# A change to a kernel

A Trainium2 kernel in raw Bass. Each change is traced through the code before it is run; then its result is given, and at the end why.

## The inputs

From the reference program:

~~~python
kernel_name = 'mk_seq_preln_d1_jaxref_r4_6bef95'
~~~

The reference program's inputs, by name, type and shape:

~~~text
L0_attn_x: float32 [16, 512, 256]
L0_attn_Wq: float32 [256, 256]
L0_attn_bq: float32 [256]
L0_attn_Wk: float32 [256, 256]
L0_attn_bk: float32 [256]
L0_attn_Wv: float32 [256, 256]
L0_attn_bv: float32 [256]
L0_attn_Wo: float32 [256, 256]
L0_attn_bo: float32 [256]
L0_attn_J_attn: float32 [16, 16, 16]
L0_attn_lambda_attn: float32 []
L0_ffn_ln_scale: float32 [256]
L0_ffn_ln_bias: float32 [256]
L0_ffn_gate_w: float32 [8, 256]
L0_ffn_Wg: float32 [8, 256, 512]
L0_ffn_Wu: float32 [8, 256, 512]
L0_ffn_Wd: float32 [8, 512, 256]
L0_ffn_sWg: float32 [256, 512]
L0_ffn_sWu: float32 [256, 512]
L0_ffn_sWd: float32 [512, 256]
~~~

## The kernel

This version passes the check below. Parts that the changes do not touch are left out, as marked.

~~~python
import concourse.bass as bass
from concourse import mybir
from contextlib import ExitStack
F32 = mybir.dt.float32
F32R = mybir.dt.float32r
BF16 = mybir.dt.bfloat16
I32 = mybir.dt.int32
ALU = mybir.AluOpType
ACT = mybir.ActivationFunctionType
AX = mybir.AxisListType
P = 128
NB, S, D = 16, 512, 256
H, HD = 16, 16
KT = D // P
TT = S // P
NT = NB * TT
HG = 4
G = H // HG
PG = P // HD
NE, INTER = 8, 512
IT = INTER // P
EPS = 1e-5
MASK = -1e30
NSLOT = 2 * NT + NE - 1
ZR = 3
# ... lines 26 to 28 left out
MROW = STACK
# ... lines 30 to 32 left out
class Batch:
    def __init__(self, i, off):
        self.i, self.off = i, off
        self.v = off if isinstance(i, int) and i == 0 else i * 2 + off
        self.par = off % 2
        self.fixed = isinstance(i, int)
    def plus(self, k):
        return Batch(self.i, self.off + k)
    def half(self):
        return self.off // 2 if self.fixed else self.i + self.off // 2
    def at_least(self, n):
        return (not self.fixed) or self.off >= n
    def at_most(self, n):
        return (not self.fixed) or self.off <= n
# ... lines 47 to 70 left out
PER_BATCH = {"xt": 2, "k": 2, "q": 2, "qj": 2, "v": 2, "mt": G, "ot": G, "ont": 2, "out": 2}
# ... lines 72 to 76 left out
    for at, (step, pl, kind, j, rel) in enumerate(PIECES):
# ... lines 78 to 90 left out
def build(nc, x, wqT, bq, wkT, bk, wvT, bv, woT, bo, J, lam, lns, lnb, gwT, Wg, Wu, Wd, sWg, sWu, sWd, out):
# ... lines 92 to 99 left out
    with top:
        def sbt(ctx, name, shape, dt=F32):
            return ctx.enter_context(nc.sbuf_tensor(name, shape, dt))
# ... lines 103 to 113 left out
def attention_stage(nc, ctx, sbt, x_v, wqT, bq, wkT, bk, wvT, bv, woT, bo, J, lam,
                    k_parts, q_parts, x1_d, xs_d, ident, ones, mv2, eps, xs_zeroed):
    def sb(name, shape, dt=F32):
        return sbt(ctx, name, shape, dt)
    def sem(name):
        return ctx.enter_context(nc.semaphore(name))
# ... lines 120 to 136 left out
    with ExitStack() as c1:
# ... lines 138 to 152 left out
        def _(sp):
            for r in range(4):
                sp.dma_start(xs1[:, r], x_v[r]).then_inc(s_x[r], 16)
            with sp.Fori(1, NB // 4) as i:
                for r in range(4):
                    sp.wait_ge(s_st, (i - 1) * 16 + 4 * r + 4)
                    sp.nop(nofuse=True)
                    sp.dma_start(xs1[:, r], x_v[bass.ds(i * 4 + r, 1)].rearrange("o p t d -> (o p) t d")).then_inc(s_x[r], 16)
# ... lines 161 to 165 left out
        def _(act):
            for t, src in ((wq, wqT), (wk, wkT), (wv, wvT), (wo, woT)):
                act.dma_start(t[:], src.rearrange("(k p) n -> p k n", p=P)).then_inc(s_w, 16)
            for g in range(2):
                for t, src in ((bq_c, bq), (bk_c, bk)):
                    act.dma_start(t[:, g:g + 1], src[g * P:(g + 1) * P].rearrange("(p o) -> p o", o=1)).then_inc(s_w, 16)
            act.dma_start(bv_b[:], bv.rearrange("(o n) -> o n", o=1).to_broadcast([P, D])).then_inc(s_w, 16)
            act.dma_start(bo_b[:], bo.rearrange("(o n) -> o n", o=1).to_broadcast([P, D])).then_inc(s_w, 16)
# ... lines 174 to 225 left out
    xT = sb("xT", [P, KT, S])
    lin = sb("lin", [P, 2, S])
    th = sb("th", [P, 2, S])
    part = {n: sb("part_" + n, [P, 2, S], F32R) for n in ("kh", "kl", "th", "tl")}
# ... lines 230 to 242 left out
    ps_rows = [ctx.enter_context(nc.psum_tensor(f"ps_rows{r}", [P, S], F32)) for r in range(2)]
    ps_cols = [ctx.enter_context(nc.psum_tensor(f"ps_cols{r}", [P, 2, S], F32)) for r in range(2)]
    ps_o = ctx.enter_context(nc.psum_tensor("ps_o", [P, S], F32))
    ps_m = ctx.enter_context(nc.psum_tensor("ps_m", [P, S], F32))
# ... lines 247 to 256 left out
    ready = {k: sem(k + "_ready") for k in PER_BATCH}
# ... lines 258 to 276 left out
    def count(kind, j, b):
# ... lines 278 to 283 left out
    def _(pe):
        def piece(b, n, place):
            for kind, j, d, before in pieces_at(b, n, place):
                if before:
                    pe.wait_ge(taken[before[0]], count(*before))
                if kind == "xt":
                    pe.wait_ge(xn_ready, d.v + 1)
                    for t in range(TT):
                        mm = nc.tensor.transpose(ps_m[:, t * P:(t + 1) * P], xn[:, t, j * P:(j + 1) * P], ident[:])
                elif kind in ("k", "q"):
                    pe.wait_ge(taken["xt"], count("xt", 1, d))
                    w = wk if kind == "k" else wq
                    for k in range(KT):
                        mm = nc.tensor.matmul(ps_m[:], w[:, k, j * P:(j + 1) * P], xT[:, k], start=k == 0, stop=k == KT - 1)
                elif kind == "qj":
                    pe.wait_ge(kth_done, d.v * 4 + 3 + j)
                    mm = nc.tensor.matmul(ps_m[:], jb[:, j], th[:, j], start=True, stop=True)
                elif kind == "v":
                    for tt in range(2):
                        t = 2 * j + tt
                        for k in range(KT):
                            mm = nc.tensor.matmul(ps_m[:, tt * D:(tt + 1) * D], xT[:, k, t * P:(t + 1) * P], wv[:, k],
                                                  start=k == 0, stop=k == KT - 1)
                elif kind == "mt":
                    pe.wait_ge(nm_ready, d.v * G + j + 1)
                    for t in range(TT):
                        mm = nc.tensor.transpose(ps_m[:, t * P:(t + 1) * P], nm[:, t].bitcast(F32), ident[:])
                elif kind == "ot":
                    pe.wait_ge(o_taken, d.v * G + j + 1)
                    for t in range(TT):
                        mm = nc.tensor.transpose(ps_m[:, t * P:(t + 1) * P], osb[:, t * P:(t + 1) * P], ident[:])
                elif kind == "ont":
                    pe.wait_ge(taken["ot"], count("ot", G - 1, d))
                    for t in range(TT):
                        mm = nc.tensor.transpose(ps_m[:, t * P:(t + 1) * P], on[:, d.par, t, j * P:(j + 1) * P], ident[:])
                elif kind == "out":
                    pe.wait_ge(taken["ont"], count("ont", 1, d))
                    for tt in range(2):
                        t = 2 * j + tt
                        for k in range(KT):
                            mm = nc.tensor.matmul(ps_m[:, tt * D:(tt + 1) * D], onT[:, k, t * P:(t + 1) * P], wo[:, k],
                                                  start=k == 0, stop=k == KT - 1)
                mm.then_inc(ready[kind], 1)
        def rows(b, n, h):
# ... lines 328 to 331 left out
            if g != 1 and it == 0 and h == 0:
                if g == 0:
                    pe.wait_ge(stack01[d.par], (d.half() + 1) * LOADS)
# ... lines 335 to 339 left out
            bank = ps_rows[h % 2]
# ... lines 341 to 344 left out
        def cols(b, n, pair):
# ... lines 346 to 350 left out
            for e in range(2):
                hh = slot(b, g) + 2 * pair + e
                mm = nc.tensor.matmul(ps_cols[pair][:, e, jt * P:S], ks[0:MROW + 2, hh, jt * P:(jt + 1) * P],
                                      qs[0:MROW + 2, hh, jt * P:S], start=True, stop=True)
            mm.then_inc(cols_ready, 1)
        def pv(b, n):
            g, jt = n // TT, n % TT
            pe.wait_ge(sel_done, b.v * STEPS + n + 1)
            if n == 0:
                pe.wait_ge(taken["v"], count("v", 1, b))
            if jt == 0 and not (b.fixed and b.off == 0 and g == 0):
                pe.wait_ge(o_taken, b.v * G + g)
            for h in range(HG):
                mm = nc.tensor.matmul(ps_o[2 * HD * h:2 * HD * (h + 1), jt * P:S], vt[:, b.par, jt, g * HG + h],
                                      probs[:, n % 2, h, jt * P:S], start=jt == 0, stop=jt == TT - 1)
            mm.then_inc(pv_done, 1)
# ... lines 367 to 386 left out
    def _(act):
        def piece(b, n, place):
            for kind, j, d, _ in pieces_at(b, n, place):
                if kind == "xt":
                    act.wait_ge(ready[kind], count(kind, j, d))
                    nc.scalar.activation(xT[:, j], ps_m[:], ACT.Copy).then_inc(taken[kind], 1)
                elif kind in ("k", "q"):
                    c = 0 if kind == "k" else 2
                    act.wait_ge(taken[kind], count(kind, j, d))
                    if kind == "k":
                        if d.at_least(1):
                            act.wait_ge(ready["qj"], d.v * 2 + j - 1)
# ... lines 399 to 404 left out
                    nc.scalar.activation(part["kh"][:, j], lin[:, j], ACT.Copy).then_inc(hi_done, 1)
                    if kind == "k":
# ... lines 407 to 409 left out
                        nc.scalar.activation(part["th"][:, j], th[:, j], ACT.Copy).then_inc(thi_done, 1)
                elif kind == "qj":
                    act.wait_ge(ready[kind], count(kind, j, d))
                    act.wait_ge(tan_out[j], d.v * 64 + 32)
                    nc.scalar.activation(part["th"][:, j], ps_m[:], ACT.Copy).then_inc(thi_done, 1)
                elif kind == "mt":
                    act.wait_ge(ready[kind], count(kind, j, d))
                    if j > 0 or d.at_least(1):
                        act.wait_ge(mrow_loaded, (d.v * G + j) * 16 * HG)
                    nc.scalar.activation(mT[0:2 * HG], ps_m[0:2 * HG], ACT.Copy).then_inc(taken[kind], 1)
                elif kind == "ont":
                    act.wait_ge(ready[kind], count(kind, j, d))
                    nc.scalar.activation(onT[:, j], ps_m[:], ACT.Copy).then_inc(taken[kind], 1)
# ... lines 423 to 429 left out
        def o_copy(b, g):
            act.wait_ge(pv_done, b.v * STEPS + (g + 1) * TT)
            if g > 0 or b.at_least(1):
                act.wait_ge(ready["ot"], b.v * G + g)
            nc.scalar.activation(osb[:], ps_o[:], ACT.Copy).then_inc(o_taken, 1)
# ... lines 435 to 450 left out
    def _(dve):
# ... lines 452 to 461 left out
        def maximum(b, n, h):
# ... lines 463 to 469 left out
            if it == TT - 1 and h == HG - 1:
                dve.wait_ge(max_done, d.v * (STEPS * HG) + (g + 1) * TT * HG)
                if g > 0 or d.at_least(1):
                    dve.wait_ge(ready["mt"], d.v * G + g)
# ... lines 474 to 479 left out
        def piece(b, n, place):
            for kind, j, d, _ in pieces_at(b, n, place):
                if kind in ("xt", "mt", "ont"):
                    continue
                dve.wait_ge(ready[kind], count(kind, j, d))
# ... lines 485 to 517 left out
        def statistics(d, t):
            if t == 0 or t == 2:
                dve.wait_ge(taken["out"], count("out", t // 2, d))
            nc.vector.bn_stats(st2[:, t], xres[:, t]).then_inc(st2_ready, 1)
            if t == TT - 1:
# ... lines 523 to 528 left out
                at = d.v * TT
# ... lines 530 to 547 left out
    def _(pool):
# ... lines 549 to 570 left out
        def batch(b):
            att = b.at_least(0) and b.at_most(NB - 1)
            for n in range(STEPS):
# ... lines 574 to 577 left out
                if n == 6 and piece_exists(b, -1):
                    d = b.plus(-1)
                    pool.wait_ge(xres_loaded, (d.v + 1) * 16)
                    nc.gpsimd.tensor_tensor(xres[:], xres[:], bo_b[:].unsqueeze(1).to_broadcast([P, TT, D]), ALU.add)\
# ... lines 582 to 585 left out
    def _(sp):
        assert NSLOT == (NB - 1) * ZR * ZR
        xs_z = xs_d.rearrange("(a p s) d -> a p (s d)", p=P, s=ZR)
        def store(d, kind, j, row, done, tile, out_sem):
            dram = k_parts if kind == "k" else q_parts
            sp.wait_ge(*done)
            sp.nop(nofuse=True)
            sp.dma_start(dram[d.par, row[0], row[1], j * PG:(j + 1) * PG].rearrange("h r t -> (h r) t"), part[tile][:, j].bitcast(F32))\
                .then_inc(out_sem[j], 16)
        def store_parts(d, kind, j):
            if kind == "k" and j == 0 and d.at_least(2):
                sp.wait_ge(stack23[1], (d.v - 1) * LOADS)
                sp.nop(nofuse=True)
# ... lines 599 to 602 left out
            if kind in ("k", "qj"):
                n = d.v * 4 + (0 if kind == "k" else 2) + j + 1
                store(d, kind, j, (0, 1), (thi_done, n), "th", tan_out)
                store(d, kind, j, (1, 1), (tlo_done, d.v * 2 + j + 1) if kind == "k" else (taken["qj"], count("qj", j, d)),
                      "tl", tan_out)
        def load_stack(d, g, groups, stack, dram, pair, done, sides=(0, 1)):
            for a, part_no in enumerate(pair):
# ... lines 610 to 615 left out
        def load_keys01(d):
            for j in range(2):
                sp.wait_ge(lin_out[j], d.v * 64 + 32)
                sp.nop(nofuse=True)
                sp.wait_ge(tan_out[j], d.v * 64 + 32)
                sp.nop(nofuse=True)
            if d.at_least(2):
                sp.wait_ge(cols_ready, (d.v - 1) * STEPS * 2)
                sp.nop(nofuse=True)
            load_stack(d, 0, 2, ks, k_parts, KEY_PARTS, stack01[d.par])
        def load_queries01(d, side):
            for j in range(2):
                sp.wait_ge((lin_out, tan_out)[side][j], (d.v + 1) * 64)
                sp.nop(nofuse=True)
            load_stack(d, 0, 2, qs, q_parts, QUERY_PARTS, stack01[d.par], (side,))
        def load_group(d, g):
            if d.at_least(1):
                sp.wait_ge(cols_ready, ((d.v - 1) * STEPS + (g + 1) * TT) * 2)
                sp.nop(nofuse=True)
            load_stack(d, g, 1, ks, k_parts, KEY_PARTS, stack23[g - 2])
            load_stack(d, g, 1, qs, q_parts, QUERY_PARTS, stack23[g - 2])
        def max_rows(d, g):
            sp.wait_ge(taken["mt"], d.v * G + g + 1)
            sp.nop(nofuse=True)
            for h in range(HG):
                sp.dma_start(qs[MROW:MROW + 2, slot(d, g) + h].bitcast(F32), mT[2 * h:2 * h + 2, :].bitcast(F32)).then_inc(mrow_loaded, 16)
        def x_of(view, d):
            return view[d.off] if d.fixed else view[bass.ds(d.v, 1)].rearrange("o p t e -> (o p) t e")
        def batch(b):
            for n in range(STEPS):
                if n == 3 and b.plus(2).at_most(NB - 1):
                    sp.wait_ge(ready["xt"], (b.v + 2) * 2)
                    sp.nop(nofuse=True)
                    sp.dma_start(xn[:], x_of(x_v, b.plus(2))).then_inc(x_loaded, 16)
                if n == 0 and b.at_least(0) and b.at_most(NB - 1):
                    load_group(b, 3)
                for place in range(2):
                    for kind, j, d, _ in pieces_at(b, n, place):
# ... lines 654 to 662 left out
                        elif kind == "out":
                            sp.wait_ge(taken["out"], count("out", j, d))
                            sp.nop(nofuse=True)
                            sp.dma_start(x_of(x1_d, d)[:, 2 * j:2 * j + 2], xres[:, 2 * j:2 * j + 2]).then_inc(x1_stored[j], 16)
                if n == 12 and b.plus(1).at_most(NB - 1):
                    load_group(b.plus(1), 2)
                if n in (9, 10, 11) and b.at_least(0) and b.at_most(NB - 2):
                    at = b.v * ZR + n - 9
                    dest = xs_z[at] if b.fixed else xs_z[bass.ds(at, 1)].rearrange("o p n -> (o p) n")
                    sp.dma_start(dest, zrows[:]).then_inc(xs_zeroed, 16)
                if n == 15 and b.at_least(0) and b.at_most(NB - 1):
                    if b.at_least(1):
                        sp.wait_ge(x1_stored[0], b.v * 16)
                        sp.nop(nofuse=True)
                        sp.wait_ge(x1_stored[1], b.v * 16)
                        sp.nop(nofuse=True)
                        sp.wait_ge(st2_ready, b.v * TT)
                        sp.nop(nofuse=True)
                    sp.dma_start(xres[:], x_of(x_v, b)).then_inc(xres_loaded, 16)
        sp.dma_start(xn[:], x_of(x_v, Batch(0, 0))).then_inc(x_loaded, 16)
# ... lines 683 to 685 left out
        sp.wait_ge(xs_zeroed, NSLOT // ZR * 16)
def moe_stages(nc, ctx, sbt, lns, lnb, gwT, Wg, Wu, Wd, sWg, sWu, sWd, out,
# ... lines 688 to 690 left out
    slot_e = sbt(ctx, "slot_e", [1, NSLOT], I32)
    rstd2 = sbt(ctx, "rstd2", [P, NT])
    shared_weights = (sWg, sWu, sWd)
    with ExitStack() as c:
        xall = sbt(c, "xall", [P, NT, D])
        with ExitStack() as c1:
            rr = sbt(c1, "rr", [P, NT])
            logits = sbt(c1, "logits", [P, NT, NE])
            gws = sbt(c1, "gws", [P, KT, NE])
            gwb = sbt(c1, "gwb", [P, KT, NE])
# ... lines 701 to 706 left out
    with ExitStack() as c:
        expert_stage(nc, c, sbt, Wg, Wu, Wd, xs_d, yo_d, ident, slot_e)
    with ExitStack() as c:
        combine_stage(nc, c, sbt, shared_weights, x1_d, yo_d, ys_d, out, ident, mv2, rstd2, pos, wgt)
def gate_stage(nc, ctx, sbt, lns, lnb, gwT, x1_d, ident, mv2, eps, rstd2, rr, logits, gws, gwb):
    def sb(name, shape, dt=F32):
        return sbt(ctx, name, shape, dt)
    def sem(name):
        return ctx.enter_context(nc.semaphore(name))
# ... lines 716 to 718 left out
    gw = sb("gw", [P, KT, NE])
    v3 = sb("v3", [P, NT])
    x1 = sb("x1g", [P, RING, TT, D])
    xT = sb("x1gT", [P, 2, KT, S])
    ps_t = [ctx.enter_context(nc.psum_tensor(f"ps_gt{r}", [P, S], F32)) for r in range(4)]
    ps_l = [ctx.enter_context(nc.psum_tensor(f"ps_gl{r}", [P, TT, NE], F32)) for r in range(2)]
    w_loaded = sem("wg_loaded")
# ... lines 726 to 741 left out
    def _(sp):
        for t, src in ((gw, gwT),):
            sp.dma_start(t[:], src.rearrange("(k p) n -> p k n", p=P)).then_inc(w_loaded, 16)
        for k in range(KT):
            for t, src in ((sc, lns), (bi, lnb)):
                sp.dma_start(t[:, k:k + 1], src[k * P:(k + 1) * P].rearrange("(p o) -> p o", o=1)).then_inc(w_loaded, 16)
        def step(i, r):
            if isinstance(i, int):
                sp.dma_start(x1[:, r], x1_d[r]).then_inc(x_loaded[r], 16)
            else:
                sp.wait_ge(turned, (i * RING + r - RING + 1) * KT)
                sp.nop(nofuse=True)
                sp.dma_start(x1[:, r], x1_d[bass.ds(i * RING + r, 1)].rearrange("o p t d -> (o p) t d")).then_inc(x_loaded[r], 16)
        over_fours(sp, step)
    @block.tensor
    def _(pe):
        def step(i, r):
# ... lines 759 to 761 left out
            for k in range(KT):
                bank = KT * (r % 2) + k
                if later or r >= 2:
                    pe.wait_ge(turned_taken, (b - 2) * KT + k + 1)
                for t in range(TT):
                    mm = nc.tensor.transpose(ps_t[bank][:, t * P:(t + 1) * P], x1[:, r, t, k * P:(k + 1) * P], ident[:])
                mm.then_inc(turned, 1)
            if later or r >= 1:
                products(b - 1, (r - 1) % 2, later or r >= 3)
        def products(b, par, later):
# ... lines 772 to 774 left out
            for t in range(TT):
                for k in range(KT):
                    mm = nc.tensor.matmul(ps_l[par][:, t], xT[:, par, k, t * P:(t + 1) * P], gws[:, k],
                                          start=k == 0, stop=k == KT - 1)
            mm.then_inc(lg_ready, 1)
# ... lines 780 to 783 left out
    def _(act):
        nc.scalar.activation(rstd2[:], mv2[:, :, 1], ACT.Sqrt, bias=eps[:, 0:1]).then_inc(root, 1)
        def step(i, r):
            b = i * RING + r
            for k in range(KT):
# ... lines 789 to 791 left out
                nc.scalar.activation(xT[:, r % 2, k], ps_t[KT * (r % 2) + k][:], ACT.Copy).then_inc(turned_taken, 1)
# ... lines 793 to 796 left out
    def _(dve):
        dve.wait_ge(w_loaded, 16 * 5)
# ... lines 799 to 807 left out
        def step(i, r):
            b = i * RING + r
            dve.wait_ge(lg_ready, b + 1)
            o = logits[:, b * TT:(b + 1) * TT] if isinstance(i, int) else logits[:, bass.ds(b * TT, TT)]
# ... lines 812 to 817 left out
class SharedExpert:
    def __init__(self, nc, ctx, sbt, tag, base, count, weights, x1_d, ys_d, ident, mv2, rstd2):
        def sb(name, shape, dt=F32):
            return sbt(ctx, name + tag, shape, dt)
        def sem(name):
            return ctx.enter_context(nc.semaphore(name + tag))
        self.nc, self.base, self.count, self.weights = nc, base, count, weights
        self.x1_d, self.ys_d, self.ident, self.mv2, self.rstd2 = x1_d, ys_d, ident, mv2, rstd2
        self.wg = sb("swg", [P, KT, INTER])
        self.wu = sb("swu", [P, KT, INTER])
        self.wd = sb("swd", [P, IT, D])
        self.x1 = sb("x1s", [P, 2, TT, D])
        self.x2 = sb("x2n", [P, 2, TT, D])
        self.x2T = sb("x2T", [P, 2, KT, S])
        self.sg = sb("sg", [P, 2, S])
        self.hT = sb("hT", [P, 2, IT, S])
        self.ysb = sb("ysb", [P, 2, 2, D])
        self.ps_t = [ctx.enter_context(nc.psum_tensor(f"ps_t{r}" + tag, [P, S], F32)) for r in range(2)]
        self.ps_g = [ctx.enter_context(nc.psum_tensor(f"ps_g{r}" + tag, [P, S], F32)) for r in range(2)]
        self.ps_u = [ctx.enter_context(nc.psum_tensor(f"ps_u{r}" + tag, [P, S], F32)) for r in range(2)]
        self.ps_y = [ctx.enter_context(nc.psum_tensor(f"ps_y{r}" + tag, [P, 2, D], F32)) for r in range(2)]
        self.w_loaded = sem("w_loaded")
# ... lines 840 to 842 left out
        self.xt_taken = sem("xt_taken")
        self.g_ready = sem("g_ready")
        self.u_ready = sem("u_ready")
        self.sg_ready = sem("sg_ready")
        self.h_ready = sem("h_ready")
        self.y_ready = sem("y_ready")
        self.y_taken = sem("y_taken")
        self.y_stored = [sem(f"y_stored{r}") for r in range(2)]
    def has(self, s):
        return s.at_least(0) and s.at_most(self.count - 1)
    def batch_of(self, view, s):
        return view[self.base + s.off] if s.fixed else view[bass.ds(s.v + self.base, 1)].rearrange("o p t d -> (o p) t d")
    def load_weights(self, eng):
        for t, src in zip((self.wg, self.wu, self.wd), self.weights):
            eng.dma_start(t[:], src.rearrange("(k p) n -> p k n", p=P)).then_inc(self.w_loaded, 16)
    def load(self, eng, s):
        if not self.has(s):
            return
        if s.at_least(2):
            eng.wait_ge(self.y_taken, (s.v - 1) * 2)
            eng.nop(nofuse=True)
        eng.dma_start(self.x1[:, s.par], self.batch_of(self.x1_d, s)).then_inc(self.x1_loaded[s.par], 16)
    def store(self, eng, s):
# ... lines 866 to 868 left out
        for j in range(2):
            eng.wait_ge(self.y_taken, s.v * 2 + j + 1)
            eng.nop(nofuse=True)
            eng.dma_start(self.batch_of(ys_v, s)[:, 2 * j:2 * j + 2], self.ysb[:, j]).then_inc(self.y_stored[j], 16)
    def transposes(self, pe, s):
# ... lines 874 to 877 left out
        for k in range(KT):
            if s.at_least(1):
                pe.wait_ge(self.xt_taken, (s.v - 1) * KT + k + 1)
            for t in range(TT):
                mm = nc.tensor.transpose(self.ps_t[k][:, t * P:(t + 1) * P], self.x2[:, s.par, t, k * P:(k + 1) * P], self.ident[:])
            mm.then_inc(self.xt_ready, 1)
    def gate_up(self, pe, s, i):
        nc = self.nc
        if i == 0:
            pe.wait_ge(self.xt_taken, (s.v + 1) * KT)
        for w, bank, freed, done in ((self.wg, self.ps_g, self.sg_ready, self.g_ready),
                                     (self.wu, self.ps_u, self.h_ready, self.u_ready)):
            if i >= 2 or s.at_least(1):
                pe.wait_ge(freed, s.v * IT + i - 1)
            for k in range(KT):
                mm = nc.tensor.matmul(bank[i % 2][:], w[:, k, i * P:(i + 1) * P], self.x2T[:, s.par, k],
                                      start=k == 0, stop=k == KT - 1)
            mm.then_inc(done, 1)
    def down(self, pe, s):
        nc = self.nc
        pe.wait_ge(self.h_ready, s.v * IT + IT)
        for j in range(2):
            if s.at_least(1):
                pe.wait_ge(self.y_taken, s.v * 2 + j - 1)
            for tt in range(2):
                t = 2 * j + tt
                for i in range(IT):
                    mm = nc.tensor.matmul(self.ps_y[j][:, tt], self.hT[:, s.par, i, t * P:(t + 1) * P], self.wd[:, i],
                                          start=i == 0, stop=i == IT - 1)
            mm.then_inc(self.y_ready, 1)
    def tensor_round(self, pe, s):
        if self.has(s):
            self.gate_up(pe, s, 0)
        if self.has(s.plus(-1)):
            self.down(pe, s.plus(-1))
        if self.has(s):
            for i in range(1, IT):
                self.gate_up(pe, s, i)
                if i == 2:
                    self.transposes(pe, s.plus(1))
    def copies(self, act, s):
        if not self.has(s):
            return
        for k in range(KT):
            act.wait_ge(self.xt_ready, s.v * KT + k + 1)
            if s.at_least(2):
                act.wait_ge(self.u_ready, (s.v - 1) * IT)
            self.nc.scalar.activation(self.x2T[:, s.par, k], self.ps_t[k][:], ACT.Copy).then_inc(self.xt_taken, 1)
    def scalar_round(self, act, s):
        if not self.has(s):
            return
        for i in range(IT):
            act.wait_ge(self.g_ready, s.v * IT + i + 1)
            if i >= 2 or s.at_least(1):
                act.wait_ge(self.h_ready, s.v * IT + i - 1)
            self.nc.scalar.activation(self.sg[:, i % 2], self.ps_g[i % 2][:], ACT.Silu).then_inc(self.sg_ready, 1)
            if i == 2:
                self.copies(act, s.plus(1))
    def norm(self, dve, s):
        if not self.has(s):
            return
        dve.wait_ge(self.x1_loaded[s.par], (s.half() + 1) * 16)
        if s.at_least(2):
            dve.wait_ge(self.xt_ready, (s.v - 1) * KT)
        for t in range(TT):
            at = (s.v + self.base) * TT + t
            if s.fixed:
                m, rs = self.mv2[:, at, 0:1], self.rstd2[:, at:at + 1]
            else:
                m, rs = self.mv2[:, bass.ds(at, 1), 0], self.rstd2[:, bass.ds(at, 1)]
            a = self.nc.vector.tensor_scalar(self.x2[:, s.par, t], self.x1[:, s.par, t], m, rs, ALU.subtract, ALU.mult)
        a.then_inc(self.x2_ready, 1)
    def product(self, dve, s, i):
        dve.wait_ge(self.u_ready, s.v * IT + i + 1)
        dve.wait_ge(self.sg_ready, s.v * IT + i + 1)
        self.nc.vector.tensor_tensor(self.hT[:, s.par, i], self.sg[:, i % 2], self.ps_u[i % 2][:], ALU.mult)\
            .then_inc(self.h_ready, 1)
    def outputs(self, dve, s):
        for j in range(2):
            dve.wait_ge(self.y_ready, s.v * 2 + j + 1)
            if s.at_least(1):
                dve.wait_ge(self.y_stored[j], s.v * 16)
            self.nc.vector.tensor_tensor(self.ysb[:, j], self.ps_y[j][:], self.x1[:, s.par, 2 * j:2 * j + 2], ALU.add)\
                .then_inc(self.y_taken, 1)
    def vector_unit(self, dve, s, i):
        if self.has(s):
            self.product(dve, s, i)
        if i == 0 and self.has(s.plus(-1)):
            self.outputs(dve, s.plus(-1))
        if i == 1 and s.at_least(1):
            self.norm(dve, s.plus(1))
def over_rounds(eng, pairs, tail, step):
    step(Batch(0, 0))
    step(Batch(0, 1))
    with eng.Fori(0, pairs) as i:
        step(Batch(i, 2))
        step(Batch(i, 3))
    for s in range(2 + 2 * pairs, 2 + 2 * pairs + tail):
        step(Batch(0, s))
def route_stage(nc, ctx, sbt, x1_d, xall, ones, mv2, rr, logits, gws, gwb, pos, wgt, slot_e):
    def sb(name, shape, dt=F32):
        return sbt(ctx, name, shape, dt)
    def sem(name):
        return ctx.enter_context(nc.semaphore(name))
    lower = sb("lower", [P, P])
    sgb = sb("sgb", [P, 2, NE])
    a = sb("ra", [P, NT, NE])
    b = sb("rb", [P, NT, NE])
    prob = sb("prob", [P, NT, NE])
    oh = [sb(f"oh{r}", [P, NT, NE]) for r in range(2)]
    rank = sb("rank", [P, NT, NE])
# ... lines 989 to 991 left out
    desc = sb("desc", [P, NE])
    one64 = sb("one64", [P, NT])
    tot = sb("tot", [P, NE])
    toti = sb("toti", [P, NE], I32)
    incl = sb("incl", [P, NE])
    base = sb("base", [P, NE])
    start = sb("start", [1, NSLOT])
    cmp_ = sb("cmp_", [1, NSLOT, NE])
    cnt = sb("cnt", [1, NSLOT])
    ps_s = ctx.enter_context(nc.psum_tensor("ps_s", [P, 2, NE], F32))
    ps_r = ctx.enter_context(nc.psum_tensor("ps_r", [P, NT, NE], F32))
    ps_n = ctx.enter_context(nc.psum_tensor("ps_n", [P, NT, NE], F32))
# ... lines 1004 to 1016 left out
    def _(pe):
        for c, w in enumerate((gws, gwb)):
            for k in range(KT):
                mm = nc.tensor.matmul(ps_s[:, c], ones[:], w[:, k], start=k == 0, stop=k == KT - 1)
        mm.then_inc(sums_ready, 1)
# ... lines 1022 to 1031 left out
    def _(pool):
# ... lines 1033 to 1036 left out
        nc.gpsimd.iota(desc[:], pattern=[[-1, NE]], base=NE, channel_multiplier=0,
                       allow_small_or_imprecise_dtypes=True).then_inc(iotas, 1)
        nc.gpsimd.iota(start[:], pattern=[[P, NSLOT]], base=0, channel_multiplier=0,
# ... lines 1040 to 1049 left out
    def _(dve):
# ... lines 1051 to 1055 left out
        def over_e(ap):
            return ap.unsqueeze(2).to_broadcast([P, NT, NE])
        def over_t(ap):
            return ap.unsqueeze(1).to_broadcast([P, NT, NE])
# ... lines 1060 to 1066 left out
        then(tt(a[:], logits[:], a[:], ALU.subtract))
# ... lines 1068 to 1070 left out
        tt(a[:], a[:], over_e(m1[:]), ALU.subtract).then_inc(exp_in, 1)
# ... lines 1072 to 1093 left out
        for e in range(NE):
# ... lines 1095 to 1097 left out
        then(tt(a[:], a[:], b[:], ALU.subtract))
# ... lines 1099 to 1103 left out
        then(nc.vector.tensor_tensor_scan(incl[:], one64[:, 0:NE], tot[:], 0.0, ALU.mult, ALU.add))
        then(tt(base[:], incl[:], tot[:], ALU.subtract))
# ... lines 1106 to 1111 left out
        then(tt(cmp_[:], start[:].unsqueeze(2).to_broadcast([1, NSLOT, NE]),
                incl[0:1].unsqueeze(1).to_broadcast([1, NSLOT, NE]), ALU.is_ge))
        then(nc.vector.tensor_reduce(cnt[:], cmp_[:], AX.X, ALU.add))
        then(nc.vector.tensor_scalar(slot_e[:], cnt[:], float(NE - 1), None, ALU.min))
def scatter_stage(nc, ctx, sbt, shared_weights, x1_d, xall, ys_d, xs_d, ident, mv2, rstd2, pos):
    FIRST, RING = SHARED_FIRST, 4
    idx = [sbt(ctx, f"idx{q}", [P, 2], I32) for q in range(RING)]
    row = [sbt(ctx, f"row{q}", [P, D]) for q in range(RING)]
# ... lines 1120 to 1122 left out
    se = SharedExpert(nc, ctx, sbt, "_1", 0, FIRST, shared_weights, x1_d, ys_d, ident, mv2, rstd2)
    block = ctx.enter_context(nc.Block())
    def rounds(eng, step):
        over_rounds(eng, (FIRST - 3) // 2, FIRST - 1 - (FIRST - 3) // 2 * 2, step)
    @block.sync
    def _(sp):
        se.load(sp, Batch(0, 0))
        se.load_weights(sp)
        se.load(sp, Batch(0, 1))
        def step(s):
            se.store(sp, s.plus(-1))
            if s.at_least(1):
                se.load(sp, s.plus(1))
        rounds(sp, step)
        for j in range(2):
            sp.wait_ge(se.y_stored[j], FIRST * 16)
    @block.tensor
    def _(pe):
        se.transposes(pe, Batch(0, 0))
        pe.wait_ge(se.w_loaded, 3 * 16)
        rounds(pe, lambda s: se.tensor_round(pe, s))
    @block.scalar
    def _(act):
        se.copies(act, Batch(0, 0))
        rounds(act, lambda s: se.scalar_round(act, s))
    @block.vector
    def _(dve):
        se.norm(dve, Batch(0, 0))
        se.norm(dve, Batch(0, 1))
        def norm_tile(s, c):
            at = s.v * 2 * TT + c
            k = slice(at, at + 1) if s.fixed else bass.ds(at, 1)
            tile = xall[:, at] if s.fixed else xall[:, k].rearrange("p o e -> p (o e)")
            mean = mv2[:, at, 0:1] if s.fixed else mv2[:, k, 0]
            nc.vector.tensor_scalar(tile, tile, mean, rstd2[:, k], ALU.subtract, ALU.mult).then_inc(normed, 1)
        def step(s):
            for i in range(IT):
                if s.at_most(NB // 2 - 1):
                    norm_tile(s, 2 * i)
                    norm_tile(s, 2 * i + 1)
                se.vector_unit(dve, s, i)
        rounds(dve, step)
    @block.gpsimd
    def _(pool):
        def stage(t, q, n):
            if n is not None:
                pool.wait_ge(scattered[q], n * 32)
            if n is not None or q > 0:
                pool.wait_ge(staged, t * 2)
            k = slice(t, t + 1) if isinstance(t, int) else bass.ds(t, 1)
            one = (lambda ap: ap[:, t]) if isinstance(t, int) else (lambda ap: ap[:, k].rearrange("p o e -> p (o e)"))
            nc.gpsimd.tensor_copy(idx[q][:], one(pos)).then_inc(staged, 1)
            pool.wait_ge(normed, t + 1)
            nc.gpsimd.tensor_copy(row[q][:], one(xall)).then_inc(staged, 1)
        def scatter(q):
            for r in range(2):
                nc.gpsimd.indirect_dma_start(xs_d[:, :], bass.IndirectOffsetOnAxis(ap=idx[q][:, r:r + 1], axis=0),
                                             row[q][:], None).then_inc(scattered[q], 16)
        stage(0, 0, None)
        for q in range(1, RING):
            stage(q, q, None)
            scatter(q - 1)
        with pool.Fori(1, NT // RING) as i:
            for q in range(RING):
                stage(i * RING + q, q, i)
                scatter((q - 1) % RING)
        pool.wait_ge(staged, NT * 2)
        scatter(RING - 1)
        for q in range(RING):
            pool.wait_ge(scattered[q], NT // RING * 32)
def expert_stage(nc, ctx, sbt, Wg, Wu, Wd, xs_d, yo_d, ident, slot_e):
    def sb(name, shape, dt=F32):
# ... lines 1195 to 1224 stand in the diff
    block = ctx.enter_context(nc.Block())
    xs_v = xs_d.rearrange("(s p) d -> s p d", p=P)
    yo_v = yo_d.rearrange("(s p) d -> s p d", p=P)
    def over_slots(eng, step):
        for s in range(3):
            step(Batch(0, s))
# ... lines 1231 to 1238 stand in the diff
    def _(sp):
# ... lines 1240 to 1359 stand in the diff
    def sem(name):
        return ctx.enter_context(nc.semaphore(name))
    BASE = SHARED_FIRST
    ROUNDS = NB // 2
    acc = sbt(ctx, "acc", [P, 2, 2 * TT, D])
    yr = [[sbt(ctx, f"yr{q}{r}", [P, D]) for r in range(2)] for q in range(TT)]
    ix = [sbt(ctx, f"ix{q}", [P, 2], I32) for q in range(TT)]
    acc_loaded = [sem(f"acc_loaded{r}") for r in range(2)]
    stored = [sem(f"stored{r}") for r in range(2)]
    staged = sem("ix_staged")
    gathered = [sem(f"gathered{q}") for q in range(TT)]
    half_done = sem("half_done")
    tile_done = sem("tile_done")
    se = SharedExpert(nc, ctx, sbt, "_2", BASE, NB - BASE, shared_weights, x1_d, ys_d, ident, mv2, rstd2)
    block = ctx.enter_context(nc.Block())
    ys_v = ys_d.rearrange("(r t) p d -> r p t d", t=2 * TT)
    out_v = out.rearrange("b s d -> (b s) d").rearrange("(r t p) d -> r p t d", p=P, t=2 * TT)
    def round_of(view, s):
        return view[s.off] if s.fixed else view[bass.ds(s.v, 1)].rearrange("o p t d -> (o p) t d")
    def rounds(eng, step):
        over_rounds(eng, ROUNDS // 2 - 2, 2, step)
    @block.sync
    def _(sp):
        def load_acc(s):
            if s.at_least(2):
                sp.wait_ge(stored[s.par], s.half() * 16)
                sp.nop(nofuse=True)
                for j in range(2):
                    sp.wait_ge(se.y_stored[j], (s.v - 1 if s.at_most(ROUNDS - 2) else NB - BASE) * 16)
                    sp.nop(nofuse=True)
            sp.dma_start(acc[:, s.par], round_of(ys_v, s)).then_inc(acc_loaded[s.par], 16)
        se.load(sp, Batch(0, 0))
        se.load_weights(sp)
        se.load(sp, Batch(0, 1))
        load_acc(Batch(0, 0))
        def step(s):
            se.store(sp, s.plus(-1))
            if s.at_least(1):
                se.load(sp, s.plus(1))
            if s.at_most(ROUNDS - 3):
                load_acc(s.plus(1))
            if s.fixed and s.off == ROUNDS - 1:
                load_acc(s)
            sp.wait_ge(tile_done, (s.v + 1) * 2 * TT)
            sp.nop(nofuse=True)
            sp.dma_start(round_of(out_v, s), acc[:, s.par]).then_inc(stored[s.par], 16)
        rounds(sp, step)
        for r in range(2):
            sp.wait_ge(stored[r], ROUNDS // 2 * 16)
    @block.tensor
    def _(pe):
        se.transposes(pe, Batch(0, 0))
        pe.wait_ge(se.w_loaded, 3 * 16)
        rounds(pe, lambda s: se.tensor_round(pe, s))
    @block.scalar
    def _(act):
        se.copies(act, Batch(0, 0))
        rounds(act, lambda s: se.scalar_round(act, s))
    @block.gpsimd
    def _(pool):
        def stage(b, q):
            if b.at_least(1):
                pool.wait_ge(tile_done, b.v * TT + q - TT + 1)
            if q > 0 or b.at_least(1):
                pool.wait_ge(staged, b.v * TT + q)
            src = pos[:, b.off * TT + q] if b.fixed else pos[:, bass.ds(b.v * TT + q, 1)].rearrange("p o r -> p (o r)")
            nc.gpsimd.tensor_copy(ix[q][:], src).then_inc(staged, 1)
        def gather(q):
            for r in range(2):
                nc.gpsimd.indirect_dma_start(yr[q][r][:], None, yo_d[:, :],
                                             bass.IndirectOffsetOnAxis(ap=ix[q][:, r:r + 1], axis=0))\
# ... lines 1431 to 1440 left out
    def _(dve):
        def add_tile(s, c):
            b, q = s.v * 2 + c // TT, c % TT
            dve.wait_ge(gathered[q], b * 32 + 32)
            at = b * TT + q
            k = slice(at, at + 1) if s.fixed else bass.ds(at, 1)
            nc.vector.scalar_tensor_tensor(out=acc[:, s.par, c], in0=yr[q][0][:], scalar=wgt[0][:, k],
                                           in1=acc[:, s.par, c], op0=ALU.mult, op1=ALU.add).then_inc(half_done, 1)
            dve.wait_ge(half_done, at + 1)
            nc.vector.scalar_tensor_tensor(out=acc[:, s.par, c], in0=yr[q][1][:], scalar=wgt[1][:, k],
                                           in1=acc[:, s.par, c], op0=ALU.mult, op1=ALU.add).then_inc(tile_done, 1)
        se.norm(dve, Batch(0, 0))
        se.norm(dve, Batch(0, 1))
        def step(s):
            for i in range(IT):
                se.vector_unit(dve, s, i)
                if i == 0:
                    dve.wait_ge(acc_loaded[s.par], (s.half() + 1) * 16)
# ... lines 1459 to 1461 left out
def kernel(**inputs):
# ... lines 1463 to 1481 left out
    args.append(nc.dram_tensor("out_0_dram", (NB, S, D), F32, kind="ExternalOutput").ap())
# ... lines 1483 to 1485 left out
~~~

## The check

Each version is built for the chip and then run in the instruction-level simulator with its race detector on. The run must end, and the outputs must be finite and agree with the reference within bounds. A version can fail by a data race, a semaphore race, a deadlock, NaN or inf, wrong values, a read of memory that it has not written, or a refusal by the build. The simulator fills memory that was never written with NaN and refuses most reads of bytes that still belong to an earlier tile.

## Change 1, to the kernel above

~~~diff
--- before.py
+++ after.py
@@ -1195,30 +1195,43 @@
         return sbt(ctx, name, shape, dt)
     def sem(name):
         return ctx.enter_context(nc.semaphore(name))
-    wg = sb("wg_e", [P, NE, KT, INTER])
-    wu = sb("wu_e", [P, NE, KT, INTER])
-    wd = sb("wd_e", [P, NE, IT, D])
+    GU = KT * INTER
+    w_hi = sb("w_hi", [P, NE, 3, GU], F32R)
+    w_lo = sb("w_lo", [P, NE, 3, GU], BF16)
+    w_in = sb("w_in", [P, 3, GU])
     xr = sb("xr", [P, 2, D])
-    xT = sb("xT_e", [P, 2, KT, P])
+    x_hi = sb("x_hi", [P, 2, KT, P], F32R)
+    x_lo = sb("x_lo", [P, 2, KT, P], F32R)
+    x_bf = sb("x_bf", [P, 2, KT, P], BF16)
     sg = sb("sg_e", [P, 2, INTER])
     h = sb("h_e", [P, 2, INTER])
-    hT = sb("hT_e", [P, 2, IT, P])
+    h_hi = sb("h_hi", [P, 2, IT, P], F32R)
+    h_lo = sb("h_lo", [P, 2, IT, P], F32R)
+    h_bf = sb("h_bf", [P, 2, IT, P], BF16)
     y = sb("y_e", [P, 2, D])
     ps_x = ctx.enter_context(nc.psum_tensor("ps_x", [P, KT, P], F32))
     ps_g = ctx.enter_context(nc.psum_tensor("ps_ge", [P, INTER], F32))
     ps_u = ctx.enter_context(nc.psum_tensor("ps_ue", [P, INTER], F32))
     ps_h = ctx.enter_context(nc.psum_tensor("ps_h", [P, IT, P], F32))
     ps_y = ctx.enter_context(nc.psum_tensor("ps_ye", [P, D], F32))
+    PARTS = 6
     w_loaded = sem("we_loaded")
+    w_ready = sem("we_ready")
+    w0_hi = sem("w0_hi")
+    p_hi = sem("p_hi")
     x_loaded = [sem(f"xe_loaded{r}") for r in range(2)]
     tx_ready = sem("tx_ready")
-    xt_taken = sem("xte_taken")
+    xh_ready = sem("xh_ready")
+    xb_ready = sem("xb_ready")
+    xl_ready = sem("xl_ready")
     g_ready = sem("ge_ready")
     sg_ready = sem("sge_ready")
     u_ready = sem("ue_ready")
     h_ready = sem("he_ready")
     th_ready = sem("th_ready")
-    ht_taken = sem("hte_taken")
+    hh_ready = sem("hh_ready")
+    hb_ready = sem("hb_ready")
+    hl_ready = sem("hl_ready")
     y_ready = sem("ye_ready")
     y_taken = sem("ye_taken")
     y_stored = [sem(f"ye_stored{r}") for r in range(2)]
@@ -1231,8 +1244,10 @@
         with eng.Fori(0, (NSLOT - 5) // 2) as i:
             step(Batch(i, 3))
             step(Batch(i, 4))
-        for s in range(NSLOT - 2, NSLOT + 1):
+        for s in range(NSLOT - 2, NSLOT + 2):
             step(Batch(0, s))
+    def exists(s):
+        return s.at_least(0) and s.at_most(NSLOT - 1)
     def rows_of(view, s):
         return view[s.off] if s.fixed else view[bass.ds(s.v, 1)].rearrange("o p d -> (o p) d")
     @block.sync
@@ -1240,120 +1255,157 @@
         for r in range(2):
             sp.dma_start(xr[:, r], xs_v[r]).then_inc(x_loaded[r], 16)
         def step(s):
-            if s.at_most(NSLOT - 3):
+            if exists(s) and s.at_most(NSLOT - 3):
                 sp.wait_ge(tx_ready, s.v + 1)
                 sp.nop(nofuse=True)
                 sp.dma_start(xr[:, s.par], rows_of(xs_v, s.plus(2))).then_inc(x_loaded[s.par], 16)
-            if s.at_least(1):
-                d = s.plus(-1)
+            if exists(s.plus(-2)):
+                d = s.plus(-2)
                 sp.wait_ge(y_taken, d.v + 1)
                 sp.nop(nofuse=True)
                 sp.dma_start(rows_of(yo_v, d), y[:, d.par]).then_inc(y_stored[d.par], 16)
         over_slots(sp, step)
         for r in range(2):
             sp.wait_ge(y_stored[r], (NSLOT + 1 - r) // 2 * 16)
-            sp.nop(nofuse=True)
     @block.gpsimd
     def _(pool):
-        for e in range(NE):
-            if e > 0:
-                pool.wait_ge(w_loaded, e * 3 * 16)
-            for t, src in ((wg, Wg), (wu, Wu), (wd, Wd)):
-                pool.dma_start(t[:, e], src[e].rearrange("(k p) n -> p k n", p=P)).then_inc(w_loaded, 16)
+        def load(e):
+            for m, src in enumerate((Wg, Wu, Wd)):
+                pool.dma_start(w_in[:, m].rearrange("p (k n) -> p k n", k=KT if m < 2 else IT),
+                               src[e].rearrange("(k p) n -> p k n", p=P)).then_inc(w_loaded, 16)
+        load(0)
+        for e in range(1, NE):
+            pool.wait_ge(w_ready, e * PARTS)
+            load(e)
+            pool.wait_ge(w_loaded, (e + 1) * 3 * 16)
+            for m in range(3):
+                nc.gpsimd.tensor_copy(w_hi[:, e, m], w_in[:, m]).then_inc(p_hi, 1)
+            pool.wait_ge(p_hi, e * 3)
+            for m in range(3):
+                nc.gpsimd.tensor_tensor(w_lo[:, e, m], w_in[:, m], w_hi[:, e, m].bitcast(F32), ALU.subtract)\
+                    .then_inc(w_ready, 2)
     @block.tensor
     def _(pe):
         def expert(s):
             at = slot_e[0:1, s.off:s.off + 1] if s.fixed else slot_e[0:1, bass.ds(s.v, 1)]
             return pe.value_load(at, min_val=0, max_val=NE - 1)
-        def weights(w, e, k):
-            return w[:, bass.ds(e, 1), k].rearrange("p o n -> p (o n)")
+        def product(bank, n, hi, lo, bf, m, e, ready, count):
+            width = GU // n
+            w = [t[:, bass.ds(e, 1), m].rearrange("p o n -> p (o n)") for t in (w_hi, w_lo)]
+            for at, (part, side) in enumerate(((hi, 0), (bf, 1), (lo, 0))):
+                if ready:
+                    pe.wait_ge(ready[at], count)
+                for k in range(n):
+                    mm = nc.tensor.matmul(bank, part[:, k], w[side][:, k * width:(k + 1) * width],
+                                          start=at == 0 and k == 0, stop=at == 2 and k == n - 1)
+            return mm
         def turn_rows(s):
             pe.wait_ge(x_loaded[s.par], (s.half() + 1) * 16)
             if s.at_least(1):
-                pe.wait_ge(xt_taken, s.v)
+                for taken_by in (xh_ready, xl_ready):
+                    pe.wait_ge(taken_by, s.v)
             for k in range(KT):
                 mm = nc.tensor.transpose(ps_x[:, k], xr[:, s.par, k * P:(k + 1) * P], ident[:])
             mm.then_inc(tx_ready, 1)
         def gate(s, e):
-            pe.wait_ge(w_loaded, e * (3 * 16) + 3 * 16)
-            pe.wait_ge(xt_taken, s.v + 1)
+            pe.wait_ge(w_ready, e * PARTS + PARTS)
             if s.at_least(1):
                 pe.wait_ge(sg_ready, s.v)
-            for k in range(KT):
-                mm = nc.tensor.matmul(ps_g[:], xT[:, s.par, k], weights(wg, e, k), start=k == 0, stop=k == KT - 1)
-            mm.then_inc(g_ready, 1)
+            product(ps_g[:], KT, x_hi[:, s.par], x_lo[:, s.par], x_bf[:, s.par], 0, e,
+                    (xh_ready, xb_ready, xl_ready), s.v + 1).then_inc(g_ready, 1)
         def up(s, e):
             if s.at_least(1):
                 pe.wait_ge(h_ready, s.v)
-            for k in range(KT):
-                mm = nc.tensor.matmul(ps_u[:], xT[:, s.par, k], weights(wu, e, k), start=k == 0, stop=k == KT - 1)
-            mm.then_inc(u_ready, 1)
+            product(ps_u[:], KT, x_hi[:, s.par], x_lo[:, s.par], x_bf[:, s.par], 1, e, None, 0).then_inc(u_ready, 1)
         def turn_hidden(s):
             pe.wait_ge(h_ready, s.v + 1)
             if s.at_least(1):
-                pe.wait_ge(ht_taken, s.v)
+                for taken_by in (hh_ready, hl_ready):
+                    pe.wait_ge(taken_by, s.v)
             for k in range(IT):
                 mm = nc.tensor.transpose(ps_h[:, k], h[:, s.par, k * P:(k + 1) * P], ident[:])
             mm.then_inc(th_ready, 1)
         def down(s):
             e = expert(s)
-            pe.wait_ge(ht_taken, s.v + 1)
             if s.at_least(1):
                 pe.wait_ge(y_taken, s.v)
-            for k in range(IT):
-                mm = nc.tensor.matmul(ps_y[:], hT[:, s.par, k], weights(wd, e, k), start=k == 0, stop=k == IT - 1)
-            mm.then_inc(y_ready, 1)
+            product(ps_y[:], IT, h_hi[:, s.par], h_lo[:, s.par], h_bf[:, s.par], 2, e,
+                    (hh_ready, hb_ready, hl_ready), s.v + 1).then_inc(y_ready, 1)
         def step(s):
+            if exists(s):
+                e = expert(s)
+                gate(s, e)
+            if exists(s.plus(-1)):
+                turn_hidden(s.plus(-1))
+            if exists(s.plus(-2)):
+                down(s.plus(-2))
+            if exists(s):
+                up(s, e)
             if s.at_most(NSLOT - 2):
                 turn_rows(s.plus(1))
-            if s.at_most(NSLOT - 1):
-                e = expert(s)
-                gate(s, e)
-            if s.at_least(1):
-                turn_hidden(s.plus(-1))
-            if s.at_most(NSLOT - 1):
-                up(s, e)
-            if s.at_least(1):
-                down(s.plus(-1))
         turn_rows(Batch(0, 0))
         over_slots(pe, step)
     @block.scalar
     def _(act):
+        def take_rows(s):
+            act.wait_ge(tx_ready, s.v + 1)
+            if s.at_least(2):
+                act.wait_ge(u_ready, s.v - 1)
+            nc.scalar.activation(x_hi[:, s.par], ps_x[:], ACT.Copy).then_inc(xh_ready, 1)
+            act.wait_ge(xh_ready, s.v + 1)
+            nc.scalar.activation(x_bf[:, s.par], x_hi[:, s.par].bitcast(F32), ACT.Copy).then_inc(xb_ready, 1)
         def step(s):
-            if s.at_most(NSLOT - 1):
+            if exists(s):
                 act.wait_ge(g_ready, s.v + 1)
                 if s.at_least(2):
                     act.wait_ge(h_ready, s.v - 1)
                 nc.scalar.activation(sg[:, s.par], ps_g[:], ACT.Silu).then_inc(sg_ready, 1)
-            if s.at_least(1):
+            if exists(s.plus(-1)):
                 d = s.plus(-1)
                 act.wait_ge(th_ready, d.v + 1)
                 if d.at_least(2):
                     act.wait_ge(y_ready, d.v - 1)
-                nc.scalar.activation(hT[:, d.par], ps_h[:], ACT.Copy).then_inc(ht_taken, 1)
+                nc.scalar.activation(h_hi[:, d.par], ps_h[:], ACT.Copy).then_inc(hh_ready, 1)
+                act.wait_ge(hh_ready, d.v + 1)
+                nc.scalar.activation(h_bf[:, d.par], h_hi[:, d.par].bitcast(F32), ACT.Copy).then_inc(hb_ready, 1)
+            if s.at_most(NSLOT - 2):
+                take_rows(s.plus(1))
+        act.wait_ge(w_loaded, 3 * 16)
+        for m in range(3):
+            nc.scalar.activation(w_hi[:, 0, m], w_in[:, m], ACT.Copy).then_inc(w0_hi, 1)
+        take_rows(Batch(0, 0))
         over_slots(act, step)
     @block.vector
     def _(dve):
         def take_rows(s):
-            dve.wait_ge(tx_ready, s.v + 1)
+            dve.wait_ge(xh_ready, s.v + 1)
             if s.at_least(2):
                 dve.wait_ge(u_ready, s.v - 1)
-            nc.vector.tensor_copy(xT[:, s.par], ps_x[:]).then_inc(xt_taken, 1)
+            nc.vector.tensor_tensor(x_lo[:, s.par], ps_x[:], x_hi[:, s.par].bitcast(F32), ALU.subtract).then_inc(xl_ready, 1)
         def step(s):
-            if s.at_most(NSLOT - 2):
-                take_rows(s.plus(1))
-            if s.at_most(NSLOT - 1):
+            if exists(s.plus(-1)):
+                d = s.plus(-1)
+                dve.wait_ge(hh_ready, d.v + 1)
+                if d.at_least(2):
+                    dve.wait_ge(y_ready, d.v - 1)
+                nc.vector.tensor_tensor(h_lo[:, d.par], ps_h[:], h_hi[:, d.par].bitcast(F32), ALU.subtract).then_inc(hl_ready, 1)
+            if exists(s.plus(-2)):
+                d = s.plus(-2)
+                dve.wait_ge(y_ready, d.v + 1)
+                if d.at_least(2):
+                    dve.wait_ge(y_stored[d.par], d.half() * 16)
+                nc.vector.tensor_copy(y[:, d.par], ps_y[:]).then_inc(y_taken, 1)
+            if exists(s):
                 dve.wait_ge(u_ready, s.v + 1)
                 dve.wait_ge(sg_ready, s.v + 1)
                 if s.at_least(2):
                     dve.wait_ge(th_ready, s.v - 1)
                 nc.vector.tensor_tensor(h[:, s.par], sg[:, s.par], ps_u[:], ALU.mult).then_inc(h_ready, 1)
-            if s.at_least(1):
-                d = s.plus(-1)
-                dve.wait_ge(y_ready, d.v + 1)
-                if d.at_least(2):
-                    dve.wait_ge(y_stored[d.par], d.half() * 16)
-                nc.vector.tensor_copy(y[:, d.par], ps_y[:]).then_inc(y_taken, 1)
+            if s.at_most(NSLOT - 2):
+                take_rows(s.plus(1))
+        for m in range(3):
+            dve.wait_ge(w0_hi, m + 1)
+            nc.vector.tensor_tensor(w_lo[:, 0, m], w_in[:, m], w_hi[:, 0, m].bitcast(F32), ALU.subtract).then_inc(w_ready, 2)
         take_rows(Batch(0, 0))
         over_slots(dve, step)
 def combine_stage(nc, ctx, sbt, shared_weights, x1_d, yo_d, ys_d, out, ident, mv2, rstd2, pos, wgt):
~~~

### Trace

1. Hunks in order.
 - Tensors: `wg`/`wu`/`wd`, `xT`, `hT` go. New are `w_hi` F32R and `w_lo` BF16 `[P, 8, 3, 1024]`, staging `w_in` `[P, 3, 1024]`, and hi/lo/bf triples for x and h. PSUM tensors stay.
 - Semaphores: `xt_taken` and `ht_taken` go. New are `w_ready`, `w0_hi`, `p_hi`, and three each for x and h.
 - `over_slots`: the tail grows by one step; `exists` is added.
 - SP: stores lag by two steps, and the last `nop` goes.
 - Pool: loads through `w_in`, splits experts 1 to 7.
 - PE: `product` makes three passes; the order is gate(s), turn_hidden(s-1), down(s-2), up(s), turn_rows(s+1).
 - ACT and DVE: make the hi/bf and lo parts; expert 0 is split by them.

2. Space. Per partition: `w_hi` 8·3·1024·4 = 98304, `w_lo` 49152, `w_in` 12288, together 159744. `xr` 2048, `x_hi` 2048, `x_lo` 2048, `x_bf` 1024 give 166912. `sg` and `h` add 8192: 175104. `h_hi` 4096, `h_lo` 4096, `h_bf` 2048: 185344. `y` 2048: 187392 bytes. The Trainium skill's SBUF page puts usable space near 208 KiB, about 212,800 bytes, leaving about 25,400. `xall` (65536) sits in an ExitStack closed before `expert_stage`. The visible outer ones are small (`slot_e` 540, `rstd2` 256, `mv2` about 512); part of the outer allocations is left out. There is no sign of overflow.

3. Trip counts. NSLOT = 2·64+7 = 135. Fixed steps are 0, 1, 2; the loop has 65 trips covering 3..132; the tail is `range(133, 137)`, 133..136. down(s-2) at 136 serves slot 134, the last. turn_rows runs to 134 under `at_most(133)`. Negative offsets at steps 0 and 1 are fixed and `exists` rejects them. In the loop, offsets minus two are 1 and 2, with v = 2i+1 and 2i+2, which are real slots.

4. Does a loop Batch with off 1 break a `half` count? For d.off = 1, `at_least(2)` is true because it is not fixed; at i=0 the wait is `y_stored[1] >= 0`, harmless, since slot 1 has no predecessor. In general d.v = 2i+1 has i earlier odd stores and `half` is i. For off 2, `half` is i+1 and the earlier even stores are 0..2i, i+1 of them. turn_rows with offs 4 and 5 waits (i+3)·16 on its parity, and slots 2i+4 and 2i+5 are each the (i+3)th load. The counts agree.

5. Weights, expert 0. Pool's `load(0)` gives `w_loaded` 48. ACT waits 48 and writes three `w_hi` pieces, `w0_hi` 1..3. DVE waits m+1, subtracts, and adds 2 to `w_ready` each time: 6. Pool waits `e * PARTS` = 6 for e=1, so DVE has finished reading `w_in`, and ACT too, since DVE waited for it. No load(1) increment can meet ACT's wait for 48, because load(1) comes after DVE, which comes after ACT.

6. Experts 1 to 7. Pool waits `(e + 1) * 3 * 16`, 96 for e=1, where every issued DMA must be complete. Three copies raise `p_hi` to 3e; Pool waits for that before the subtraction reads `w_hi`, which covers the same-engine read. Three subtractions take `w_ready` from 6e to 6e+6. The next load waits 6(e+1), so `w_in` is free. At e=7 the total is 48. PE waits `e * PARTS + PARTS`, so lo of e is complete and hi was complete before it. Can DVE and Pool increments mix? Pool's begin only after DVE's 6, so each value has one source.

7. Increment of 2 on a compute instruction. The Trainium skill's overview says compute semaphores increment by 1. Does that refuse `.then_inc(w_ready, 2)`? It contrasts with the DMA's 16; nothing printed says a larger compute increment is refused, and 3·2 = PARTS agrees in arithmetic. A residual build risk remains.

8. Operands. `product` pairs F32R with F32R for `(hi, 0)` and `(lo, 0)`, and BF16 with BF16 for `(bf, 1)`. Gate width is 1024/2 = 512, one bank; down is 1024/4 = 256, matching `ps_y` `[P, 256]`. Packing `p (k n)` with k = 2 or 4 matches slices `k*width`. start occurs only at at=0, k=0, and stop only at at=2, k=n-1, in a bank each product owns. Pool touches only SBUF. DVE's lo subtraction has one PSUM input. DMAs go into F32 `w_in`, so no cast arises. Pool writes F32R itself; the Trainium skill does not say how Pool rounds it, but lo is taken from the stored hi, so a changed rounding is absorbed in lo.

9. x buffers. ACT writes x_hi(s) after tx_ready s+1 and, for s≥2, u_ready s-1, which means up(s-2) finished; up follows gate, which waited xh, xb and xl of s-2. So the old hi, bf and lo readers, including DVE's read of `x_hi` and ACT's own, are done. `x_bf` waits `xh_ready`. DVE waits `xh_ready` s+1, so ACT and DVE never read `ps_x` together. turn_rows(s) waits both `xh_ready` and `xl_ready` at s before rewriting `ps_x`. `up` carries no x waits, but the same step's gate took them.

10. h buffers. h_hi(d) waits y_ready d-1, so down(d-2) is finished, and that waited all three parts. h_lo carries the same wait. `ps_h` is read by ACT then DVE under `hh_ready`; turn_hidden waits hh and hl at s. `h` is rewritten after th_ready s-1, `sg` after h_ready s-1, `ps_g` after sg_ready s, `ps_u` after h_ready s, `ps_y` after y_taken s.

11. Deadlock hand run. PE: turn_rows(0); gate(0) waits expert 0, xh, xb, xl at 1, from the ACT and DVE preambles. up(0), then turn_rows(1) needs xh, xl ≥ 1. ACT step 0: Silu(0), take_rows(1). DVE step 0: h(0), take_rows(1). PE step 1: gate(1), turn_hidden(0) with h_ready 1, up(1), turn_rows(2); SP loaded row 2 after tx_ready 1. ACT step 1 makes h_hi(0). DVE step 1 makes h_lo(0), then h(1). PE step 2: gate(2), turn_hidden(1) needs h_ready 2 from DVE step 1, down(0) needs hl 1 from DVE step 1. DVE step 2 waits hh 2, y_ready 1, both before up(2).

12. Middle step s: down(s-2) needs y_taken s-2 from DVE step s-1, and DVE step s-1 needs no PE step later than s-1. ACT's y_ready s-2 is down(s-3), PE step s-1. A gate for a late expert waits for Pool, which depends on nothing in the slot loop, so no cycle forms. Tail: at 135, turn_hidden(134) and down(133); at 136, down(134) with hh, hb, hl at 135 made in step 135. SP ends on 68·16 and 67·16; even slots number 68, odd 67.

13. Values. The dropped term is x_lo·w_lo, and the bf16 rounding affects only the w_lo term, so the product stays close to fp32. down's `e` is loaded for its own slot, s-2, whose gate already waited for that expert.

14. Weighing: no fault was found. The riskiest access is the reuse of `w_in` across DVE, ACT and Pool, closed by `pool.wait_ge(w_ready, e * PARTS)` and `p_hi`. What remains is builder rules on increment 2 and Pool's F32R output. The forecast is a pass.

Verdict before the run: it passes the check (chance of passing: 85 in 100).

### Result

The version passed the check.

## Why change 1 passed

A near version failed with a data race:

~~~text
PsumBankConflict: PSUM bank conflict (core 0): DVE READ(ps_x) and the earlier Activation READ(ps_x) both use PSUM bank 0, partitions 0-31, and nothing orders them: the earlier instruction is Activation instruction #1018 and engine DVE is only synchronized with Activation instructions through #1017.
Prior Instruction I-11854 : ACT Activation out=[dt.bfloat16@x_bf_set:[[512, 128], [1, 256]]] in=[dt.float32@ps_x_set:[[256, 128], [1, 256]], 0, 1, 0] func=ActivationFunctionType.Copy  update:S[xb_ready]++1
[cut]
~~~

From that version to this one:

~~~diff
--- before.py
+++ after.py
@@ -1303,5 +1303,5 @@
             pe.wait_ge(x_loaded[s.par], (s.half() + 1) * 16)
             if s.at_least(1):
-                for taken_by in (xh_ready, xb_ready, xl_ready):
+                for taken_by in (xh_ready, xl_ready):
                     pe.wait_ge(taken_by, s.v)
             for k in range(KT):
@@ -1321,5 +1321,5 @@
             pe.wait_ge(h_ready, s.v + 1)
             if s.at_least(1):
-                for taken_by in (hh_ready, hb_ready, hl_ready):
+                for taken_by in (hh_ready, hl_ready):
                     pe.wait_ge(taken_by, s.v)
             for k in range(IT):
@@ -1353,5 +1353,6 @@
                 act.wait_ge(u_ready, s.v - 1)
             nc.scalar.activation(x_hi[:, s.par], ps_x[:], ACT.Copy).then_inc(xh_ready, 1)
-            nc.scalar.activation(x_bf[:, s.par], ps_x[:], ACT.Copy).then_inc(xb_ready, 1)
+            act.wait_ge(xh_ready, s.v + 1)
+            nc.scalar.activation(x_bf[:, s.par], x_hi[:, s.par].bitcast(F32), ACT.Copy).then_inc(xb_ready, 1)
         def step(s):
             if exists(s):
@@ -1366,5 +1367,6 @@
                     act.wait_ge(y_ready, d.v - 1)
                 nc.scalar.activation(h_hi[:, d.par], ps_h[:], ACT.Copy).then_inc(hh_ready, 1)
-                nc.scalar.activation(h_bf[:, d.par], ps_h[:], ACT.Copy).then_inc(hb_ready, 1)
+                act.wait_ge(hh_ready, d.v + 1)
+                nc.scalar.activation(h_bf[:, d.par], h_hi[:, d.par].bitcast(F32), ACT.Copy).then_inc(hb_ready, 1)
             if s.at_most(NSLOT - 2):
                 take_rows(s.plus(1))
~~~

`x_bf` and `h_bf` are where this could most easily have broken. `x_hi` is copied out of `ps_x` by ACT and raises `xh_ready`. DVE then waits `xh_ready` at `s.v + 1` and reads `ps_x` for `x_lo`. That wait orders only the first ACT read.

In the near version a second ACT instruction, `activation(x_bf[:, s.par], ps_x[:], ACT.Copy)`, also read `ps_x`, and DVE waited for nothing that covered it. The message names this pair: the earlier instruction updates `xb_ready` with input `ps_x`, and DVE is synchronized through #1017 but not #1018. Both use bank 0, partitions 0-31.

Here the copy reads `x_hi[:, s.par].bitcast(F32)` in SBUF, after `act.wait_ge(xh_ready, s.v + 1)`, which covers the same-engine read of fresh data. ACT's only read of `ps_x` is therefore complete before DVE's begins. `h_bf` is changed in the same way behind `hh_ready`; a conflict on `ps_h` was not run.

The deciding rule, from the message and the Trainium skill's PSUM page, is that two engines may not access one bank and quadrant unordered, two reads included.

On a chip. No chip run of this version is shown, and a pass in the simulator leaves that open.

The trace in hindsight. The forecast was right. Step 9 decided it, with step 10 for `ps_h`. Its reason is short: "DVE waits `xh_ready` s+1, so ACT and DVE never read `ps_x` together". The near version had that same wait and still conflicted. What closes it is that `x_bf` takes its input from `x_hi`, which the step does not quote. Step 14 ranks `w_in` reuse as riskiest and passes over this pair.

Recounted and right: 187392 bytes, 65 trips, slots 3..132, final waits of 68 and 67 stores, `w_ready` ending at 48.

Step 2 left part of the outer allocations unseen, and step 11's "waits expert 0" assumes slot 0's value. The result settles the build doubts: the increment of 2 and Pool's F32R output were accepted.

To carry over. When a change makes a second copy of a PSUM tile on one engine while another engine also reads that tile, check that the other engine's read is ordered with the last PSUM read and not only the first, because two unordered reads of one bank and quadrant by two engines also conflict.
